# A change to a kernel

A Trainium2 kernel in raw Bass. Each change is traced through the code before it is run; then its result is given, and at the end why.

## The inputs

From the reference program:

~~~python
kernel_name = 'mk_macaron_d1_jaxref_r8_1e8380'
~~~

The reference program's inputs, by name, type and shape:

~~~text
L0_attn_x: float32 [32, 256, 128]
L0_attn_in_w1: float32 [512, 128]
L0_attn_conv_w1: float32 [256, 1, 4]
L0_attn_conv_b1: float32 [256]
L0_attn_xp_w1: float32 [40, 256]
L0_attn_dtp_w1: float32 [256, 8]
L0_attn_dtp_b1: float32 [256]
L0_attn_A_log1: float32 [256, 16]
L0_attn_Dvec1: float32 [256]
L0_attn_out_w1: float32 [128, 256]
L0_attn_in_w2: float32 [512, 128]
L0_attn_conv_w2: float32 [256, 1, 4]
L0_attn_conv_b2: float32 [256]
L0_attn_xp_w2: float32 [40, 256]
L0_attn_dtp_w2: float32 [256, 8]
L0_attn_dtp_b2: float32 [256]
L0_attn_A_log2: float32 [256, 16]
L0_attn_Dvec2: float32 [256]
L0_attn_out_w2: float32 [128, 256]
L0_ffn_gate_w: float32 [8, 128]
L0_ffn_wg: float32 [8, 512, 128]
L0_ffn_wu: float32 [8, 512, 128]
L0_ffn_wd: float32 [8, 128, 512]
~~~

## The kernel

This version passes the check below. Parts that the changes do not touch are left out, as marked.

~~~python
from contextlib import ExitStack
import concourse.bass as bass
from concourse import mybir
F32 = mybir.dt.float32
F32R = mybir.dt.float32r
I32 = mybir.dt.int32
U32 = mybir.dt.uint32
ALU = mybir.AluOpType
ACT = mybir.ActivationFunctionType
AX_X = mybir.AxisListType.X
P = 128
DMA = 16
# ... lines 13 to 21 left out
POOL_AT = {"rstd": 1, "du": 9}
ACT_AT = {"xn": 3.0, "silus": 2.0, "xnT": 6.5, "hi": 3.5, "BT": 8.0, "parts": 8.5, "ln": 9.0, "gT": 12.0,
    "duT0": 12.5, "duT1": 14.5, "res": 13.5}
PE_AT = {"z": 3.0, "skip": 4, "xdbl": 4.5, "xt": 6.0, "BT": 8.0, "dt": 8.5, "gT": 11.5, "out0": 12.5,
    "out1": 12.5, "duT0": 12.5, "duT1": 14.0}
CONV_AT = {0.0: (0, 3, 1), 0.6: (1, 0, 1), 1.6: (1, 1, 1), 2.0: (1, 2, 2), 14.0: (0, 0, 2), 15.0: (0, 2, 1)}
# ... lines 28 to 41 stand in the diff
    whole, part = divmod(n, NSTATE)
    return (u + whole) * len(POOL_UNITS) + sum(m < part for m in POOL_UNITS)
def on_pool(n):
    return n % NSTATE in POOL_UNITS
def on_turn(n):
    return n % NSTATE in TURNED_UNITS
# ... lines 48 to 52 left out
def vector_before(u, n):
    whole, part = divmod(n, NSTATE)
    mine = [m for m in range(NSTATE) if m not in POOL_UNITS and m not in TURNED_UNITS]
    return (u + whole) * len(mine) + sum(m < part for m in mine)
# ... lines 57 to 62 left out
def wait(eng, sem, value):
    if isinstance(value, int) and value <= 0:
        return
    eng.wait_ge(sem, value)
def macaron_kernel(nc, x, gateT, wgT, wuT, wdT, inT, xpT, dtpT, chan, outT, ident, tri, e_rank,
                   e_reset, tile_rank, dest, pad, out):
    T, D = x.shape
    L = 256
    NT = T // P
    NP = T // (2 * L)
    E = gateT.shape[1]
    I = wgT.shape[1] // E
# ... lines 75 to 77 left out
    NS = 16
# ... lines 79 to 83 left out
    S = 2
    W = S * L
    G = 4
    NG = NT // G
    HT = 2
    TP = HT * P
    TILES = -(-(2 * T + E * (TP - 1)) // TP)
    TILES = -(-TILES // 4) * 4
    assert D == P and C == 2 and I == 512 and W == 512 and NG == NP and NG % 2 == 0
    CONV, CB, DTB, DSK, ALOG = 0, 4, 5, 6, 7
    xn_rows = nc.dram_tensor("token_rows", [T, D], F32, kind="Internal").ap()
    rows = nc.dram_tensor("state_rows", [2, 2 * NS, W], F32, kind="Internal").ap()
    yt = nc.dram_tensor("token_outputs", [2 * T + 4 * TP, D], F32, kind="Internal").ap()
    with ExitStack() as ctx:
# ... lines 98 to 101 left out
        X = sb("X", [P, NT, D])
# ... lines 103 to 119 left out
        slot_out = sb("slot_out", [P, TILES * HT], U32)
        slot_token = sb("slot_token", [P, TILES * HT], I32)
# ... lines 122 to 132 left out
        wt = sb("wt", [P, 2, NT])
# ... lines 134 to 151 left out
        def carve(at, n):
            return buf[:, at:at + n]
        xin = carve(0, 4 * HT * D).rearrange("p (b h d) -> p b h d", h=HT, d=D)
        x_hi = parts[:, 0:2 * TP].rearrange("p (b d) -> p b d", d=TP)
        x_lo = parts[:, 2 * TP:4 * TP].rearrange("p (b d) -> p b d", d=TP)
        w_hi = parts[:, 4 * TP:4 * TP + 4 * I].rearrange("p (b w) -> p b w", w=2 * I)
        w_lo = parts[:, 4 * TP + 4 * I:].rearrange("p (b w) -> p b w", w=2 * I)
        wd_e = carve(1040, 4 * IC * D).rearrange("p (b w) -> p b w", w=IC * D)
        sg = carve(3088, 2 * 2 * TP).rearrange("p (b w) -> p b w", w=2 * TP)
        hid = carve(4112, 2 * IC * TP).rearrange("p (b w) -> p b w", w=IC * TP)
# ... lines 162 to 168 stand in the diff
        shift_all = carve(3 * G * P, NT)
        before = carve(3 * G * P + NT, P)
        part_of = carve(13872, 2 * NT)
        col_of = carve(14000, 2 * NT)
# ... lines 173 to 178 stand in the diff
        LG = carve(11312, NT * E).rearrange("p (t e) -> p t e", e=E)
        O12 = carve(11824, 2 * E * NT).rearrange("p (k e t) -> p k e t", k=2, e=E)
        MK = carve(12848, E * NT).rearrange("p (e t) -> p e t", e=E)
        CS = carve(13360, E * NT)
        ST = carve(13872, NT * 6).rearrange("p (t k) -> p t k", k=6)
        tc8 = buf[0:1, 14256:14256 + TILES * E].rearrange("p (t e) -> p t e", e=E)
        assert 14256 + TILES * E <= BUF
        y_pre = wd_sb[:, 0:Y_BUFS * G * 2, :].rearrange("p (b t k) d -> p b t k d", t=G, k=2)
        duT = wd_sb[:, Y_BUFS * G * 2:, :].rearrange("p (q c) d -> p q (c d)", c=C)
        assert E * IC == Y_BUFS * G * 2 + G * C
        y_in = carve(0, 8 * G * D).rearrange("p (b t k d) -> p b t k d", t=G, k=2, d=D)
        SLi = carve(11040, 2 * NT).bitcast(I32)
        SLp = carve(11168, 2 * NT).bitcast(I32)
        dA = over[:, 0:R * CW].rearrange("p (b c s t) -> p b c s t", b=R, c=C, s=S)
        hs = carve(0, R * CW).rearrange("p (b w) -> p b w", b=R)
        hC = carve(R * CW, R * CW).rearrange("p (b w) -> p b w", b=R)
        Cs = carve(2 * R * CW, R * W).rearrange("p (b w) -> p b w", b=R)
        rest = R * (2 * CW + W)
        prod = carve(rest, 2 * CW).rearrange("p (b w) -> p b w", b=2)
        Bs = carve(rest + 2 * CW, 2 * W).rearrange("p (b w) -> p b w", b=2)
        tmp = over[:, R * CW:(R + 1) * CW]
        xnT = carve(rest + 3 * CW, 2 * W).rearrange("p (b s t) -> p b s t", b=2, s=S)
        gat = carve(rest + 4 * CW, CW)
        assert rest + 5 * CW + 2 * KW * DI == BUF and 14256 + TILES * E <= BUF - 2 * KW * DI
        tapW = carve(BUF - 2 * KW * DI, 2 * KW * DI).rearrange("p (r j d) -> p r j d", r=2, j=KW)
        tap_diag = carve(BUF - 2 * KW * DI, 2 * KW * DI).rearrange("p (k j d) -> p k j d", k=2 * C, j=KW)
        BCs = [sb(f"BCs{r}", [ROWS, W], F32R) for r in (0, 1)]
        bc_out = sb("bc_out", [BC, W])
        BT = I1[:, :, :].rearrange("p r (q n) -> p r q n", n=NS)
# ... lines 208 to 214 left out
        bank = [pairs[i // 2][:, (i % 2) * 512:(i % 2 + 1) * 512] for i in range(8)]
        B_bank = bank[2:4]
        def turned_bank(n, c):
            last = (vector_before(0, n) - 1) % 2
            return B_bank[last if c else 1 - last]
        def half_in(n, b):
            return 1 if b == (vector_before(0, n) - 1) % 2 else 0
        names = """
# ... lines 223 to 232 stand in the diff
        s = {n: sem(n) for n in names}
        block = ctx.enter_context(nc.Block())
        @block.sync
        def _(sp):
            for dst, src in [(id_sb[:, :], ident), (tri_sb[:, :], tri), (gate_sb[:, :], gateT),
                             (rank_sb[:, :], e_rank), (er_sb[:, :], e_reset), (tn_sb[:, :], tile_rank),
                             (dest_sb[:, :, :], dest)]:
                sp.dma_start(dst, src).then_inc(s["loaded_s"], DMA)
            for j in range(4):
                t0, t1 = j * NT // 4, (j + 1) * NT // 4
                sp.dma_start(X[:, t0:t1, :], x[t0 * P:t1 * P, :].rearrange("(t p) d -> p t d", p=P)
                             ).then_inc(s[f"loaded_x{j}"], DMA)
            def store_tokens(m, g):
                sp.wait_ge(s["xn_done"], m * NG + g + 1)
                sp.wait_ge(s["xn_act"], m * NG + g + 1)
                sp.dma_start(xn_rows[g * G * P:(g + 1) * G * P, :].rearrange("(t p) d -> p t d", p=P),
                             rowsN[:, g % ROW_BUFS, :, :]).then_inc(s[f"xn_stored{g % ROW_BUFS}"], DMA)
            for g in range(NG):
                store_tokens(0, g)
            sp.wait_ge(s["dtp_zeroed"], 1)
            for dst, src in [(in_sb[:, :, :], inT.rearrange("r p n -> p r n")),
# ... lines 254 to 258 left out
                sp.dma_start(dst, src).then_inc(s["loaded_m"], DMA)
            for k in range(2 * C):
                sp.dma_start(dtp_sb[BC + RK:BC + RK + 1, k // C, (k % C) * P:(k % C + 1) * P],
                             chan[k // C, :, k % C, DTB:DTB + 1].rearrange("p n -> n p"),
                             allow_slow_non_contiguous=True).then_inc(s["loaded_m"], DMA)
            def outputs_there(m):
                for b in range(4):
                    sp.wait_ge(s[f"st{b}"], (m + 1) * TILES // 4 * HT * DMA)
# ... lines 267 to 269 left out
            def load_early(g):
                wait(sp, s["comb_done"], g - Y_BUFS + 1)
                sp.dma_start(y_pre[:, g % Y_BUFS, :, :, :], y_rows(g)).then_inc(s[f"y_pre{g % Y_BUFS}"], DMA)
            for g in range(MIDDLE):
                load_early(g)
            def store_rows(u, r):
                sp.wait_ge(s["bc_copied"], u + 1)
                sp.dma_start(rows[r, :, :], bc_out[:, :]).then_inc(s["bc_stored"], DMA)
            def fetch_C(u, r, n):
                if n == 0:
                    sp.wait_ge(s["bc_stored"], (u + 1) * DMA)
                    sp.sem_inc(s["fetch_turn"], 1)
                wait(sp, s["hC_ready"], u * NS + n + 1 - R)
                sp.dma_start(Cs[:, n % R, :], rows[r, NS + n:NS + n + 1, :].broadcast_to([P, W])
                             ).then_inc(s[f"C_in{n % R}"], DMA)
            def fetch_B(u, r, n):
                turn = pool_before(u, n)
                if n == POOL_UNITS[0]:
                    sp.wait_ge(s["bc_stored"], (u + 1) * DMA)
                    sp.sem_inc(s["fetch_turn"], 1)
                wait(sp, s["pool_mul_done"], turn - 1)
                sp.dma_start(Bs[:, turn % 2, :], rows[r, n:n + 1, :].broadcast_to([P, W])
                             ).then_inc(s[f"B_in{turn % 2}"], DMA)
            def pair_rows(p, last):
                for r in range(2):
                    u = p * 2 + r
                    for n in range(NS):
# ... lines 297 to 305 left out
                        if n == SP_AT["rows"] and not (last and r == 1):
                            store_rows(u + 1, 1 - r)
                        if r == 1 and n == SP_AT["rows"] and MIDDLE + Y_BUFS + p < NG:
                            load_early(MIDDLE + Y_BUFS + p)
# ... lines 310 to 313 left out
            for g in range(MIDDLE, MIDDLE + Y_BUFS):
# ... lines 315 to 319 left out
            for g in range(NG):
                store_tokens(1, g)
            sp.wait_ge(s["gated"], 2 * NP)
            sp.dma_start(wg_sb, wgT).then_inc(s["loaded_w"], DMA)
            sp.dma_start(wu_sb, wuT).then_inc(s["loaded_w"], DMA)
            sp.wait_ge(s["scaled_done"], turned_before(2 * NP, 0))
            sp.wait_ge(s["comb_done"], NG)
            sp.dma_start(wd_sb[:, :, :], wdT).then_inc(s["loaded_w"], DMA)
            outputs_there(1)
            for g in range(NG + 3):
# ... lines 330 to 339 stand in the diff
        @block.gpsimd
        def _(pool):
            pool.memset(ones_sb[:, :], 1.0).then_inc(s["consts"], 1)
            pool.memset(half[:, :], -0.5).then_inc(s["consts"], 1)
            pool.memset(dtp_sb[:, :, :], 0.0).then_inc(s["dtp_zeroed"], 1)
            pool.dma_start(pad_sb[:, :], pad).then_inc(s["pad_in"], DMA)
            moment_steps = [0]
            def then(ins):
                moment_steps[0] += 1
                ins.then_inc(s["moment"], 1)
                pool.wait_ge(s["moment"], moment_steps[0])
            def moe(m):
                def moments(c):
                    q = slice(CHUNKS[c] * G, CHUNKS[c + 1] * G)
                    pool.wait_ge(s["stats_done"], m * NG + CHUNKS[c + 1])
                    pool.tensor_tensor(mean[:, q], ST[:, q, 1], ST[:, q, 4], ALU.add)
                    pool.tensor_tensor(SLf[:, 0, q], ST[:, q, 2], ST[:, q, 5], ALU.add)
                    then(pool.tensor_tensor(ve[:, q], ST[:, q, 1], ST[:, q, 4], ALU.subtract))
                    pool.tensor_scalar(mean[:, q], mean[:, q], 0.5, None, ALU.mult)
                    then(pool.tensor_tensor(ve[:, q], ve[:, q], ve[:, q], ALU.mult))
                    pool.tensor_scalar(SLf[:, 0, q], SLf[:, 0, q], 1.0 / D, EPS, ALU.mult, ALU.add)
                    then(pool.tensor_scalar(ve[:, q], ve[:, q], 0.25, None, ALU.mult))
                    then(pool.tensor_tensor(ve[:, q], ve[:, q], SLf[:, 0, q], ALU.add))
                    pool.tensor_tensor(rs[:, q], ve[:, q], half[:, q], ALU.pow).then_inc(s["rstd_done"], 1)
                for c in range(len(CHUNKS) - 1):
                    moments(c)
                NBATCH = 2 * NT // NB
                for k in range(NBATCH):
                    pool.wait_ge(s["is_col"], m * NBATCH + k + 1)
                    wait(pool, s["hot_pe"], m * NBATCH + k - 1)
                    pool.tensor_tensor(hot_col[:, k % 2, 0:POOL_B, :], is_col[:, k % 2, 0:POOL_B, :],
                                       dest1[:, k * NB:k * NB + POOL_B].unsqueeze(2).broadcast_to([P, POOL_B, COLS]),
                                       ALU.mult).then_inc(s["hot_pool"], 1)
                def get_tokens(i):
                    wait(pool, s["turned_pe"], m * TILES + i - 3)
                    pool.sem_inc(s["out_turn"], 1)
                    for h in range(HT):
                        pool.indirect_dma_start(
                            out=xin[:, i % 4, h, :], out_offset=None, in_=xn_rows[:, :],
                            in_offset=bass.IndirectOffsetOnAxis(ap=slot_token[:, i * HT + h:i * HT + h + 1], axis=0)
                        ).then_inc(s[f"xin{i % 4}"], DMA)
                def put_outputs(i):
                    pool.wait_ge(s["yo_act"], m * TILES + i + 1)
                    pool.sem_inc(s["out_turn"], 1)
                    for h in range(HT):
                        pool.indirect_dma_start(
                            out=yt[:, :], out_offset=bass.IndirectOffsetOnAxis(
                                ap=slot_out[:, i * HT + h:i * HT + h + 1], axis=0),
                            in_=yo[:, i % 4, h, :], in_offset=None).then_inc(s[f"st{i % 4}"], DMA)
                for b in range(ROW_BUFS):
                    pool.wait_ge(s[f"xn_stored{b}"], (m + 1) * NG // ROW_BUFS * DMA)
# ... lines 391 to 398 left out
            def rstd(p):
                pool.wait_ge(s["dve_norm"], done(DVE_NORM, "aggr", p))
                pool.sem_inc(s["rstd_turn"], 1)
                pool.tensor_scalar(ve[:, G:2 * G], MV[:, :, 0], -1.0, None, ALU.mult)
                pool.tensor_scalar(ve[:, 0:G], MV[:, :, 1], EPS, None, ALU.add).then_inc(s["vareps_pre"], 1)
# ... lines 404 to 406 left out
                pool.tensor_tensor(shift[:, :], ve[:, G:2 * G], rs[:, 0:G], ALU.mult).then_inc(s["shift_pre"], 1)
            def product(p, r, n):
# ... lines 409 to 417 left out
                pool.tensor_tensor(prod[:, k, :].rearrange("p (c w) -> p c w", c=C),
                                   du[r].rearrange("p (c w) -> p c w", c=C),
                                   Bs[:, k, :].unsqueeze(1).broadcast_to([P, C, W]),
                                   ALU.mult).then_inc(s["pool_mul_done"], 1)
            def times_C(p, r, n):
# ... lines 423 to 428 left out
                pool.tensor_tensor(hC[:, b, :].rearrange("p (c w) -> p c w", c=C),
                                   hs[:, b, :].rearrange("p (c w) -> p c w", c=C),
                                   Cs[:, b, :].unsqueeze(1).broadcast_to([P, C, W]),
                                   ALU.mult).then_inc(s["hC_ready"], 1)
# ... lines 433 to 442 left out
            def size_times_input(p, r):
                pool.wait_ge(s["dve_pre"], done(DVE_PRE, f"delta{r}", p))
                pool.tensor_tensor(du[r], delta[r], xc[r], ALU.mult).then_inc(s["du_done"], 1)
            rstd(0)
            size_times_input(0, 0)
            pair(0, True, False)
            for p in range(1, NP - 1):
# ... lines 450 to 455 stand in the diff
            seq = [0]
            def chain(ins, name="route_dve", count=0):
                if name == "route_dve":
                    seq[0] += 1
                    count = seq[0]
                ins.then_inc(s[name], 1)
                dve.wait_ge(s[name], count)
# ... lines 463 to 466 left out
            iota = bank[5][:, 0:COLS]
            def moe(m):
                def stats(g):
                    for t in range(G):
                        ins = V.bn_stats(ST[:, bass.ds(g * G + t, 1), :], X[:, bass.ds(g * G + t, 1), :])
                    ins.then_inc(s["stats_done"], 1)
# ... lines 473 to 481 left out
                if m == 1:
                    dve.wait_ge(s["xt_pre"], NP)
# ... lines 484 to 488 left out
                V.tensor_scalar(before[:, :], tri_sb[:, :], 1.0, None, ALU.subtract).then_inc(s["before_done"], 1)
# ... lines 490 to 492 left out
                ins.then_inc(s["gate_spread"], 1)
                def normalise_for_logits(g):
                    wait(dve, s["xt_done"], m * NG + g + 1 - ROW_BUFS)
                    wait(dve, s[f"xn_stored{g % ROW_BUFS}"], (m * NG + g) // ROW_BUFS * DMA)
                    for t in range(ACT_TILES, G):
                        at = g * G + t
                        ins = V.tensor_scalar(rowsN[:, g % ROW_BUFS, t, :], X[:, at, :], mean[:, at:at + 1],
                                              rs[:, at:at + 1], ALU.subtract, ALU.mult)
# ... lines 501 to 506 stand in the diff
                    dve.wait_ge(s["pad_in"], DMA)
                    chain(V.tensor_scalar(pad_out, pad_out, float(P), pad_sb[:, 0:1], ALU.mult, ALU.add))
                    chain(V.tensor_scalar(pad_out, pad_out, 1.0, None, ALU.add))
                    if m == 0:
                        chain(V.tensor_scalar(dest1, dest1, 1.0, None, ALU.add))
                def choose(q):
                    dve.wait_ge(s["logits_act"], m * 4 + q + 1)
                    ts = slice(q * NT // 4, (q + 1) * NT // 4)
                    shape = [P, E, NT // 4]
                    LGq, LGe = LG[:, ts, :], LG[:, ts, :].rearrange("p t e -> p e t")
                    ranks = rank_sb[:, :].unsqueeze(2).broadcast_to(shape)
                    for k in range(2):
                        one = O12[:, k, :, ts]
                        chain(V.tensor_reduce(best[:, k, ts], LGq, AX_X, ALU.max))
                        chain(V.tensor_tensor(one, LGe, best[:, k, ts].unsqueeze(1).broadcast_to(shape), ALU.is_equal))
                        chain(V.tensor_tensor(one, one, ranks, ALU.mult))
                        chain(V.tensor_reduce(I1[:, k, ts], one.rearrange("p e t -> p t e"), AX_X, ALU.max))
                        chain(V.tensor_tensor(one, ranks, I1[:, k, ts].unsqueeze(1).broadcast_to(shape), ALU.is_equal))
                        if k == 0:
                            chain(V.scalar_tensor_tensor(out=LGq, in0=one.rearrange("p e t -> p t e"), scalar=-3e38,
                                                         in1=LGq, op0=ALU.mult, op1=ALU.add))
                    chain(V.tensor_tensor(MK[:, :, ts], O12[:, 0, :, ts], O12[:, 1, :, ts], ALU.add), "mask_done",
# ... lines 529 to 533 left out
                for c in range(NCH):
# ... lines 535 to 538 left out
                    dve.wait_ge(s["rstd_done"], m * NCH + c + 1)
                    q = slice(CHUNKS[c] * G, CHUNKS[c + 1] * G)
                    V.scalar_tensor_tensor(out=shift_all[:, q], in0=mean[:, q], scalar=-1.0, in1=rs[:, q],
                                           op0=ALU.mult, op1=ALU.mult).then_inc(s["shift_all_done"], 1)
# ... lines 543 to 548 left out
                chain(V.tensor_tensor(SLf[:, 0, :], best[:, 1, :], best[:, 0, :], ALU.subtract), "diff_done", m + 1)
                dve.wait_ge(s["route_act"], m + 1)
                chain(V.tensor_scalar(SLf[:, 0, :], SLf[:, 1, :], 1.0, None, ALU.add))
                chain(V.reciprocal(SLf[:, 0, :], SLf[:, 0, :]))
                chain(V.tensor_scalar(wt[:, 0, :], SLf[:, 0, :], 0.5, None, ALU.mult))
                chain(V.tensor_tensor(wt[:, 1, :], wt[:, 0, :], SLf[:, 1, :], ALU.mult))
                dve.wait_ge(s["route_pe"], 4 * (m + 1))
                tot = bank[7][:, 0:E * NT]
                chain(V.tensor_tensor_scan(CS[:, :], er_sb[:, :], tot, 0.0, ALU.mult, ALU.add))
                CS3 = CS[:, :].rearrange("p (e t) -> p e t", e=E)
                chain(V.tensor_scalar(cnti[:, 0, :], CS3[:, :, NT - 1], float(TP - 1), None, ALU.add))
                chain(V.tensor_scalar(cnti[:, 1, :], cnti[:, 0, :], TP.bit_length() - 1, None, ALU.logical_shift_right))
                chain(V.tensor_copy(cnt[:, 0, :], cnti[:, 1, :]))
                chain(V.tensor_tensor_scan(cnt[:, 1, :], ones_sb[:, 0:E], cnt[:, 0, :], 0.0, ALU.mult, ALU.add))
                chain(V.tensor_tensor(cnt[:, 2, :], cnt[:, 1, :], cnt[:, 0, :], ALU.subtract))
                chain(V.tensor_scalar(cnt[:, 3, :], cnt[:, 2, :], float(TP), None, ALU.mult))
                chain(V.tensor_tensor(CS[:, :], CS[:, :], bank[2][:, 0:E * NT], ALU.add))
                chain(V.tensor_tensor(CS3, CS3, cnt[:, 3, :].unsqueeze(2).broadcast_to([P, E, NT]), ALU.add))
                for k in range(2):
                    chain(V.tensor_tensor(O12[:, k, :, :], O12[:, k, :, :], CS3, ALU.mult))
# ... lines 569 to 588 stand in the diff
                chain(V.tensor_reduce(tef[:, :], tc8[:, :, :], AX_X, ALU.add))
                chain(V.tensor_scalar(te[:, :], tef[:, :], float(E - 1), None, ALU.min), "experts_done", m + 1)
                slots = bank[4][:, 0:COLS]
                dve.wait_ge(s["hot_pe"], (m + 1) * NBATCH)
                V.tensor_scalar(slot_token[:, :], slots, 1.0, -1.0, ALU.max, ALU.add)
                chain(V.tensor_scalar(empty, slots, 0.5, None, ALU.is_lt))
                V.tensor_scalar(slot_token[:, :], slot_token[:, :], 1, None, ALU.logical_shift_right)
                chain(V.tensor_tensor(empty, empty, pad_out, ALU.mult))
                chain(V.scalar_tensor_tensor(out=slot_out[:, :], in0=slots, scalar=-1.0, in1=empty,
                                             op0=ALU.add, op1=ALU.add), "ids_ready", m + 1)
# ... lines 599 to 605 left out
                def low_w(i, q, e):
# ... lines 607 to 611 left out
                    wait(dve, s["down_pe"], m * TILES + i - 3)
                    V.tensor_copy(wd_e[:, q, :].rearrange("p (c d) -> p c d", d=D),
                                  wd_sb[:, bass.ds(e * IC, IC), :]).then_inc(s["wlo_dve"], 1)
                def hidden(i, b, h):
                    H = 2 * (m * TILES + i) + h
                    dve.wait_ge(s["silu_act"], H + 1)
                    dve.wait_ge(s["up_pe"], H + 1)
                    wait(dve, s["down_pe"], m * TILES + i - 1)
                    V.tensor_tensor(hid[:, b, h * 2 * TP:(h + 1) * 2 * TP], sg[:, h, :], bank[2 + h][:, :],
                                    ALU.mult).then_inc(s["hid_dve"], 1)
# ... lines 622 to 639 left out
            def combine(m, g, rows):
                for k in range(2):
                    for t in range(G):
                        xt = X[:, bass.ds(g * G + t, 1), :].rearrange("p t d -> p (t d)")
                        ins = V.scalar_tensor_tensor(out=xt, in0=rows[:, t, k, :], scalar=wt[:, k, bass.ds(g * G + t, 1)],
                                                     in1=xt, op0=ALU.mult, op1=ALU.add)
                    ins.then_inc(s["comb_done" if k else "comb_first"], 1)
                    if k == 0:
                        dve.wait_ge(s["comb_first"], m * NG + g + 1)
            moe(0)
            def combine_early(g):
                dve.wait_ge(s[f"y_pre{g % Y_BUFS}"], (g // Y_BUFS + 1) * DMA)
# ... lines 652 to 673 left out
            V.tensor_scalar(negA[:, :, :, :], negA[:, :, :, :], -1.0, None, ALU.mult).then_inc(s["negA_done"], 1)
# ... lines 675 to 677 left out
            for b in range(4):
                dve.wait_ge(s[f"st{b}"], TILES // 4 * HT * DMA)
            chain(V.memset(dA[:, :, :, :, 0:1], 0.0))
            def layernorm(p):
                wait(dve, s["act_norm"], done(ACT_NORM, "xn", p - 1))
                dve.wait_ge(s["comb_done"], p + 1)
# ... lines 684 to 686 left out
                ins.then_inc(s["dve_norm"], 1)
                dve.wait_ge(s["dve_norm"], done(DVE_NORM, "stats", p))
# ... lines 689 to 691 left out
                ins.then_inc(s["dve_norm"], 1)
# ... lines 693 to 696 left out
            def step_size(p, r):
                dve.wait_ge(s["act_pre"], done(ACT_PRE, f"ln{r}", p))
                V.scalar_tensor_tensor(out=delta[r], in0=pairs[3][:, :], scalar=0.0, in1=tmp, op0=ALU.max,
                                       op1=ALU.add).then_inc(s["dve_pre"], 1)
# ... lines 701 to 706 left out
            def product(p, r, n):
# ... lines 708 to 712 left out
                for c in range(C):
                    wait(dve, s[f"scan_done{c}"], N)
                    V.tensor_tensor(bank[c], du[r][:, c * W:(c + 1) * W], B_bank[vector_before(0, n) % 2], ALU.mult).then_inc(s["mul_done"], 1)
            def scan(p, r, n):
# ... lines 717 to 720 left out
                if on_pool(n):
                    turn = pool_before(u, n)
                    dve.wait_ge(s["pool_mul_done"], turn + 1)
                    for c in range(C):
                        dve.wait_ge(s[f"dP_ready{c}"], turn + 1)
                        for q in range(S):
                            w = slice(c * W + q * L, c * W + (q + 1) * L)
                            ins = V.tensor_tensor_scan(hs[:, b, w], bank[c][:, q * L:(q + 1) * L],
                                                       prod[:, turn % 2, w], 0.0, ALU.mult, ALU.add)
# ... lines 730 to 732 left out
                for c in range(C):
                    w = slice(c * W, (c + 1) * W)
# ... lines 735 to 740 left out
                    V.tensor_tensor_scan(hs[:, b, w], dA[:, b, c, :, :].rearrange("p s t -> p (s t)"),
                                         source, 0.0, ALU.mult, ALU.add).then_inc(s[f"scan_done{c}"], 1)
            def pair(p, first, last):
                for r in range(2):
# ... lines 745 to 747 left out
                    for n in range(NS):
# ... lines 749 to 758 left out
                        if n + 0.5 == DVE_AT["sum"] and r == 1 and MIDDLE + p < NG:
                            combine_early(MIDDLE + p)
# ... lines 761 to 764 left out
                        if n + 0.5 == DVE_AT["size"]:
                            step_size(pv, rv)
                        if r == 0 and not last and n + 0.5 == DVE_AT["stats"]:
                            layernorm(p + 1)
            combine_early(0)
            layernorm(0)
# ... lines 771 to 790 stand in the diff
            A = nc.scalar
            def moe(m):
                def evacuate(g):
                    act.wait_ge(s["xt_done"], m * NG + g + 1)
                    wait(act, s["lT_pe"], m * NG + g - 1)
                    A.activation(xnTr[:, g % 2, :], bank[g % 2], ACT.Copy).then_inc(s["xnT_done"], 1)
                def normalise_rows(g):
                    act.wait_ge(s["shift_all_done"], m * (len(CHUNKS) - 1) + chunk_of(g) + 1)
                    wait(act, s["xt_done"], m * NG + g + 1 - ROW_BUFS)
                    wait(act, s[f"xn_stored{g % ROW_BUFS}"], (m * NG + g) // ROW_BUFS * DMA)
                    for t in range(ACT_TILES):
                        at = g * G + t
                        ins = A.activation(rowsN[:, g % ROW_BUFS, t, :], X[:, at, :], ACT.Identity,
                                           bias=shift_all[:, at:at + 1], scale=rs[:, at:at + 1])
                    ins.then_inc(s["xn_act"], 1)
                def copy_logitsT(q):
                    act.wait_ge(s["lT_pe"], (m * 4 + q + 1) * G)
                    wait(act, s["lback_pe"], m * 4 + q - 1)
                    A.activation(logitsT[:, q % 2, :], bank[4 - q % 2], ACT.Copy).then_inc(s["lT_act"], 1)
                def copy_logits(q):
                    act.wait_ge(s["lback_pe"], m * 4 + q + 1)
                    A.activation(LG[:, q * 4 * G:(q + 1) * 4 * G, :].rearrange("p (j t) e -> p j t e", j=4),
                                 bank[6].rearrange("p (t j e) -> p j t e", t=G, j=4)[:, :, :, 0:E],
                                 ACT.Copy).then_inc(s["logits_act"], 1)
# ... lines 815 to 821 left out
                for g in range(NG):
                    evacuate(g)
                    if g + 2 < NG:
# ... lines 825 to 834 left out
                act.wait_ge(s["diff_done"], m + 1)
                A.activation(SLf[:, 1, :], SLf[:, 0, :], ACT.Exp).then_inc(s["route_act"], 1)
                NBATCH = 2 * NT // NB
                for k in range(NBATCH):
                    act.wait_ge(s["is_col"], m * NBATCH + k + 1)
                    wait(act, s["hot_pe"], m * NBATCH + k - 1)
                    for j in range(POOL_B, NB):
# ... lines 842 to 847 stand in the diff
                    wait(act, s["up_pe"], 2 * (m * TILES + i) - 2)
                    A.activation(x_hi[:, b, :], bank[6][:, 0:TP], ACT.Copy).then_inc(s["xhi_act"], 1)
                def expert_of(i):
                    return act.value_load(te[0:1, bass.ds(i, 1)], min_val=0, max_val=E - 1)
                def high_w(i, b, e):
                    wait(act, s["up_pe"], 2 * (m * TILES + i) - 2)
                    wait(act, s["wlo_dve"], m * TILES + i - 1)
                    for k, w in ((0, wg_sb), (1, wu_sb)):
                        ins = A.activation(w_hi[:, b, k * I:(k + 1) * I], w[:, bass.ds(e * I, I)], ACT.Copy)
                    ins.then_inc(s["whi_act"], 1)
                def silu(i, h):
                    H = 2 * (m * TILES + i) + h
                    act.wait_ge(s["gate_pe"], H + 1)
                    wait(act, s["hid_dve"], H - 1)
                    A.activation(sg[:, h, :], bank[h][:, :], ACT.Silu).then_inc(s["silu_act"], 1)
                def copy_out(i, q, k):
                    act.wait_ge(s["down_pe"], m * TILES + i + 1)
                    wait(act, s[f"st{q}"], (m * (TILES // 4) + k) * HT * DMA)
                    A.activation(yo[:, q, :, :], bank[7][:, 0:HT * D].rearrange("p (h d) -> p h d", h=HT),
                                 ACT.Copy).then_inc(s["yo_act"], 1)
# ... lines 868 to 889 left out
            A.activation(negA[:, :, :, :], ch[:, :, :, ALOG:ALOG + NS], ACT.Exp).then_inc(s["expA_done"], 1)
# ... lines 891 to 893 left out
            def normalise(p):
                act.wait_ge(s["shift_pre"], p + 1)
                wait(act, s["xt_pre"], p)
                for t in range(G):
                    ins = A.activation(xn4[:, t, :], X[:, bass.ds(p * G + t, 1), :].rearrange("p t d -> p (t d)"),
                                       ACT.Identity, bias=shift[:, t:t + 1], scale=rs[:, t:t + 1])
                ins.then_inc(s["act_norm"], 1)
            def copy_gated(u):
                for h in range(2):
                    act.wait_ge(s["gT_pe"], 2 * u + h + 1)
                    A.activation(gat[:, h * W:(h + 1) * W], bank[6 + h], ACT.Copy).then_inc(s["gT_done"], 1)
            def normT(p):
                act.wait_ge(s["xt_pre"], p + 1)
                wait(act, s["pe_pre"], done(PE_PRE, "z1_1", p - 1))
                src = bank[7].rearrange("p (s t) -> p s t", s=S)
                A.activation(xnT[:, 0, :, :], src, ACT.Copy).then_inc(s["act_norm"], 1)
                A.activation(xnT[:, 1, :, ::-1], src, ACT.Copy).then_inc(s["act_norm"], 1)
# ... lines 911 to 920 left out
            def split_hi(p, r):
# ... lines 922 to 924 left out
                A.activation(bc_out[:, :], bank[6][0:BC, :], ACT.Copy).then_inc(s["bc_copied"], 1)
# ... lines 926 to 936 left out
            def residual(u, p):
                act.wait_ge(s["pe_post"], 2 * u + 2)
                A.activation(X[:, p * G:(p + 1) * G, :], bank[6].rearrange("p (t d) -> p t d", t=G),
                             ACT.Copy).then_inc(s["res_done"], 1)
            def decay(p, r, n):
                u = p * 2 + r
                wait(act, s["scan_done1"], u * NS + n + 1 - R)
                if n == 0:
                    act.wait_ge(s["dve_pre"], done(DVE_PRE, f"delta{r}", p))
                for c in range(C):
                    ins = A.activation(dA[:, n % R, c, :, 1:],
                                       delta[r][:, c * W:(c + 1) * W].rearrange("p (s t) -> p s t", s=S)[:, :, 1:],
                                       ACT.Exp, scale=negA[:, r, c, n:n + 1])
                ins.then_inc(s["dA_ready"], 1)
            def decay_to_bank(p, r, n):
                u = p * 2 + r
                for c in range(C):
                    act.wait_ge(s[f"scan_done{c}"], u * NS + n - 1)
                    A.activation(bank[c], delta[r][:, c * W:(c + 1) * W], ACT.Exp,
                                 scale=negA[:, r, c, n:n + 1]).then_inc(s[f"dP_ready{c}"], 1)
            def columns_of_B(u):
                act.wait_ge(s["BT_pe"], u + 1)
                A.activation(BT[:, u % 2, :, :], bank[7][:, 0:G * NS].rearrange("p (q n) -> p q n", n=NS),
                             ACT.Copy).then_inc(s["BT_done"], 1)
            def copy_duT(u, k):
# ... lines 962 to 964 left out
                A.activation(duT[:, 2 * k:2 * k + 2, :], bank[7].rearrange("p (q d) -> p q d", q=2),
                             ACT.Copy).then_inc(s["duT_done"], 1)
            def scale_by_B(u, n):
# ... lines 968 to 970 left out
                for q in range(G):
                    ins = A.activation(scaled[:, turned_before(u, n) % 2, q, :], duT[:, q, :], ACT.Copy,
                                       scale=BT[:, u % 2, q, n:n + 1])
# ... lines 974 to 1002 left out
            def pair(p, first, last):
                for r in range(2):
                    pv, rv = (p, 1) if r == 0 else (p + 1, 0)
                    prep = not (last and r == 1)
                    for n in range(NS):
# ... lines 1008 to 1010 left out
                        if n + DECAY_LEAD < NS:
                            if not on_pool(n + DECAY_LEAD):
                                decay(p, r, n + DECAY_LEAD)
                        elif prep and not on_pool(n + DECAY_LEAD - NS):
                            decay(pv, rv, n + DECAY_LEAD - NS)
                        beside(p, r, n + 0.5, first, last)
            normalise(0)
            normT(0)
            silus(0, 0)
            split_hi(0, 0)
# ... lines 1021 to 1030 stand in the diff
                pair(p, False, False)
# ... lines 1032 to 1037 stand in the diff
            pe.wait_ge(s["loaded_s"], 7 * DMA)
            pe.wait_ge(s["consts"], 2)
            def moe(m):
                def turn(g):
                    pe.wait_ge(s["xn_done"], m * NG + g + 1)
                    pe.wait_ge(s["xn_act"], m * NG + g + 1)
                    wait(pe, s["xnT_done"], m * NG + g - 1)
                    for t in range(G):
                        ins = M.transpose(bank[g % 2][:, t * P:(t + 1) * P], rowsN[:, g % ROW_BUFS, t, :], id_sb[:, :])
                    ins.then_inc(s["xt_done"], 1)
                def logits(g):
                    q, j = g // 4, g % 4
                    pe.wait_ge(s["xnT_done"], m * NG + g + 1)
                    if j == 0:
                        wait(pe, s["lT_act"], m * 4 + q - 1)
                    M.matmul(bank[4 - q % 2], gate_pad[:, j, :], xnTr[:, g % 2, :],
                             start=(j == 0), stop=(j == 3)).then_inc(s["lT_pe"], 1)
                def turn_logits(q):
                    pe.wait_ge(s["lT_act"], m * 4 + q + 1)
# ... lines 1057 to 1061 left out
                    ins.then_inc(s["lback_pe"], 1)
                def rank(q):
                    pe.wait_ge(s["mask_done"], m * 4 + q + 1)
                    ts = slice(q * NT // 4, (q + 1) * NT // 4)
# ... lines 1066 to 1070 left out
                M.matmul(bank[5][:, P:COLS], ones_sb[:, :], tri_sb[:, 0:COLS - P], start=True, stop=False)
                M.matmul(bank[5][:, P:COLS], ones_sb[:, :], ones_sb[:, 0:COLS - P], start=False,
                         stop=True).then_inc(s["iota_done"], 1)
                pe.wait_ge(s["gate_spread"], m + 1)
                pe.wait_ge(s["before_done"], m + 1)
                turn(0)
                for g in range(NG):
                    if g + 1 < NG:
                        turn(g + 1)
                    logits(g)
                    if g % 4 == 0 and g:
                        turn_logits(g // 4 - 1)
                turn_logits(3)
                for q in range(4):
                    rank(q)
                NBATCH = 2 * NT // NB
# ... lines 1087 to 1093 stand in the diff
                    ins.then_inc(s["hot_pe"], 1)
                pe.wait_ge(s["experts_done"], m + 1)
                pe.wait_ge(s["loaded_w"], (3 + 3 * m) * DMA)
                def turn_slots(i, q, k):
                    pe.wait_ge(s[f"xin{q}"], (m * (TILES // 4) + k + 1) * HT * DMA)
                    wait(pe, s["xlo_dve"], m * TILES + i)
                    for h in range(HT):
                        ins = M.transpose(bank[6][:, h * P:(h + 1) * P], xin[:, q, h, 0:D], id_sb[:, :])
                    ins.then_inc(s["turned_pe"], 1)
                def product(bk, b, at):
                    for c in range(2):
                        cols = slice(at + c * P, at + (c + 1) * P)
# ... lines 1106 to 1109 left out
                def gate(i, b, h):
# ... lines 1111 to 1114 left out
                    wait(pe, s["silu_act"], H - 1)
                    product(bank[h], b, h * 2 * P).then_inc(s["gate_pe"], 1)
                def up(i, b, h):
                    wait(pe, s["hid_dve"], 2 * (m * TILES + i) + h - 1)
                    product(bank[2 + h], b, I + h * 2 * P).then_inc(s["up_pe"], 1)
                def down(i, b, q):
                    pe.wait_ge(s["hid_dve"], 2 * (m * TILES + i) + 2)
                    wait(pe, s["yo_act"], m * TILES + i)
                    for h in range(HT):
# ... lines 1124 to 1127 left out
                    ins.then_inc(s["down_pe"], 1)
# ... lines 1129 to 1146 left out
            pe.wait_ge(s["yo_act"], TILES)
            pe.wait_ge(s["loaded_m"], 10 * DMA)
            def turn_norm(p):
                pe.wait_ge(s["act_norm"], done(ACT_NORM, "xn", p))
# ... lines 1151 to 1154 left out
                ins.then_inc(s["xt_pre"], 1)
            def convolve(p, r, c, j0, taps):
                if j0 == 0:
                    pe.wait_ge(s["act_norm"], done(ACT_NORM, "xnTrev", p))
# ... lines 1159 to 1228 left out
            def turn_B(u):
                pe.wait_ge(s["bc_copied"], u + 1)
                pe.wait_ge(s["act_pre"], done(ACT_PRE, f"z1_{u % 2}", u // 2))
                pe.wait_ge(s["act_norm"], done(ACT_NORM, "xnTrev", min((u + 1) // 2, NP - 1)))
# ... lines 1233 to 1364 left out
def kernel(**inputs):
# ... lines 1366 to 1370 left out
    T, D = x.shape[0] * x.shape[1], x.shape[2]
    wg, wu, wd = a["ffn_wg"], a["ffn_wu"], a["ffn_wd"]
    E, I, _ = wg.shape
    NT, IC = T // P, I // P
    NS, RK = a["attn_A_log1"].shape[1], a["attn_dtp_w1"].shape[1]
# ... lines 1376 to 1385 left out
    tiles = -(-(-(-(2 * T + E * (2 * P - 1)) // (2 * P))) // 4) * 4
# ... lines 1387 to 1420 left out
~~~

## The check

Each version is built for the chip and then run in the instruction-level simulator with its race detector on. The run must end, and the outputs must be finite and agree with the reference within bounds. A version can fail by a data race, a semaphore race, a deadlock, NaN or inf, wrong values, a read of memory that it has not written, or a refusal by the build. The simulator fills memory that was never written with NaN and refuses most reads of bytes that still belong to an earlier tile.

## Change 1, to the kernel above

~~~diff
--- before.py
+++ after.py
@@ -28,14 +28,15 @@
 SUM_AT = {6: (0, 1, 2), 7: (3, 4), 9: (5, 6), 11: (7, 8), 12: (9,), 13: (10,), 15: (11,), 16: (12, 13), 18: (14,
     15)}
 SP_AT = {"rows": 8}
-EARLY, MIDDLE, Y_BUFS = 9, 12, 3
+EARLY, MIDDLE, Y_BUFS = 11, 12, 3
 NSTATE = 16
 POOL_UNITS = (3, 9, 15)
 TURNED_UNITS = (2, 4, 6, 8, 10, 12, 14)
 SCALE_AT = {0.5: (0, 4), 1.5: (0, 6), 3.0: (0, 8), 6.0: (0, 10), 9.0: (0, 12), 12.0: (0, 14), 15.5: (1, 2)}
 MUL_AT = {0: 3, 4: 9, 11: 15}
 FETCH_C, FETCH_B, DECAY_LEAD = 3, 7, 3
-ACT_TILES = 2
+DVE_SECOND = 1
+ACT_TILES = 3
 ROW_BUFS = 8
 CHUNKS = (0, 1, 4, 8, 12, 16)
 def pool_before(u, n):
@@ -162,7 +163,7 @@
         yo = carve(6160, 4 * HT * D).rearrange("p (b h d) -> p b h d", h=HT, d=D)
         rowsN = carve(6656, ROW_BUFS * G * D).rearrange("p (b t d) -> p b t d", t=G, d=D)
         xnTr = carve(2048, 2 * G * P).rearrange("p (b d) -> p b d", d=G * P)
-        COLS, NB, POOL_B = TILES * HT, 8, 6
+        COLS, NB, POOL_B, PART_B = TILES * HT, 8, 5, 6
         EP = P // G
         gate_pad = carve(0, G * P).rearrange("p (j c) -> p j c", c=P)
         logitsT = carve(G * P, 2 * G * P).rearrange("p (b c) -> p b c", b=2)
@@ -173,6 +174,7 @@
         dest1 = dest_sb[:, :, :].rearrange("p t k -> p (t k)")
         pad_out = carve(10752, COLS)
         empty = carve(10896, COLS)
+        lanes = carve(10896, P)
         hot_part = carve(0, 2 * NB * P).rearrange("p (b j c) -> p b j c", j=NB, c=P)
         is_col = carve(2048, 2 * NB * COLS).rearrange("p (b j c) -> p b j c", j=NB, c=COLS)
         hot_col = carve(4352, 2 * NB * COLS).rearrange("p (b j c) -> p b j c", j=NB, c=COLS)
@@ -223,10 +225,10 @@
             fetch_turn rstd_turn out_turn aggr_turn loaded_x0 loaded_x1 loaded_x2 loaded_x3 loaded_s loaded_m
             loaded_w pad_in y_pre0 y_pre1 y_pre2 y_in0 y_in1 y_in2 y_in3 consts xn_stored0 xn_stored1 xn_stored2 xn_stored3 xn_stored4 xn_stored5 xn_stored6 xn_stored7 iota_done
             hot_pe hot_part is_col hot_pool hot_act ids_ready
-            gate_spread shift_all_done xn_act lT_pe lT_act lback_pe stats_done dve_norm act_norm xt_pre rstd_done xn_done moment before_done xt_done xnT_done
+            gate_spread shift_all_done xn_act lT_pe lT_act lback_pe stats_done dve_norm act_norm xt_pre rstd_done xn_done moment parts_known hot_apart before_done xt_done xnT_done
             logit_done logits_act route_dve route_pe route_act xin0 xin1 xin2
             xin3 st0 st1 st2 st3 turned_pe xhi_act xlo_dve whi_act wlo_dve gate_pe up_pe
-            silu_act hid_dve down_pe yo_act comb_done comb_first stored diff_done mask_done slots_done
+            silu_act hid_dve down_pe yo_act comb_done comb_first comb_weighed comb_pool stored diff_done mask_done slots_done
             experts_done expA_done dtp_zeroed diag_ready taps_spread taps_ready parts_ready skip_ready gT_pe gT_done BT_pe BT_done duT_pe duT_done scaled_done turned0 turned1 gated du_done dve_pre
             act_pre pe_pre vareps_pre rstd_pre shift_pre res_done pe_post negA_done bcB_ready bc_copied bc_stored C_in0 C_in1 C_in2 C_in3 B_in0 B_in1 dA_ready
             dP_ready0 dP_ready1 mul_done pool_mul_done scan_done0 scan_done1 hC_ready y_done""".split()
@@ -330,10 +332,12 @@
                 if g < NG:
                     if g >= 4:
                         sp.wait_ge(s["comb_done"], NG + g - 3)
+                        sp.wait_ge(s["comb_pool"], g - 3)
                     sp.dma_start(y_in[:, g % 4, :, :, :], y_rows(g)).then_inc(s[f"y_in{g % 4}"], DMA)
                 if g >= 3:
                     h = g - 3
                     sp.wait_ge(s["comb_done"], NG + h + 1)
+                    sp.wait_ge(s["comb_pool"], h + 1)
                     sp.dma_start(out[h * G * P:(h + 1) * G * P, :].rearrange("(t p) d -> p t d", p=P),
                                  X[:, h * G:(h + 1) * G, :]).then_inc(s["stored"], DMA)
             sp.wait_ge(s["stored"], NG * DMA)
@@ -450,6 +454,14 @@
                 pair(p, False, False)
             pair(NP - 1, False, True)
             moe(1)
+            def add_second(g):
+                tiles = slice(g * G + DVE_SECOND, (g + 1) * G)
+                pool.wait_ge(s["comb_weighed"], g + 1)
+                pool.wait_ge(s["comb_first"], NG + g + 1)
+                pool.tensor_tensor(X[:, tiles, :], X[:, tiles, :], y_in[:, g % 4, DVE_SECOND:, 1, :],
+                                   ALU.add).then_inc(s["comb_pool"], 1)
+            for g in range(NG):
+                add_second(g)
         @block.vector
         def _(dve):
             V = nc.vector
@@ -501,6 +513,7 @@
                     ins.then_inc(s["xn_done"], 1)
                 def constants():
                     dve.wait_ge(s["iota_done"], m + 1)
+                    chain(V.tensor_copy(lanes, iota[:, 0:P]))
                     chain(V.tensor_copy(slot_token[:, :], iota))
                     chain(V.tensor_scalar(slot_token[:, :], slot_token[:, :], 7, None, ALU.bitwise_and))
                     chain(V.tensor_copy(pad_out, slot_token[:, :]))
@@ -569,20 +582,22 @@
                     chain(V.tensor_reduce(SLf[:, k, :], O12[:, k, :, :].rearrange("p e t -> p t e"), AX_X, ALU.add))
                 chain(V.tensor_copy(SLi.rearrange("p (t k) -> p t k", k=2), SLf[:, :, :].rearrange("p k t -> p t k")))
                 chain(V.tensor_scalar(SLp, SLi, P - 1, None, ALU.bitwise_and))
-                chain(V.tensor_copy(part_of, SLp))
+                chain(V.tensor_copy(part_of, SLp), "parts_known", m + 1)
                 chain(V.tensor_scalar(SLp, SLi, P.bit_length() - 1, None, ALU.logical_shift_right))
                 chain(V.tensor_copy(col_of, SLp))
                 NBATCH = 2 * NT // NB
                 for k in range(NBATCH):
                     js = slice(k * NB, (k + 1) * NB)
                     wait(dve, s["hot_pool"], m * NBATCH + k - 1)
-                    wait(dve, s["hot_act"], m * NBATCH + k - 1)
+                    wait(dve, s["hot_act"], 2 * (m * NBATCH + k - 1))
                     V.tensor_tensor(is_col[:, k % 2, :, :], iota.unsqueeze(1).broadcast_to([P, NB, COLS]),
                                     col_of[:, js].unsqueeze(2).broadcast_to([P, NB, COLS]),
                                     ALU.is_equal).then_inc(s["is_col"], 1)
                     wait(dve, s["hot_pe"], m * NBATCH + k - 1)
-                    V.tensor_tensor(hot_part[:, k % 2, :, :], iota[:, 0:P].unsqueeze(1).broadcast_to([P, NB, P]),
-                                    part_of[:, js].unsqueeze(2).broadcast_to([P, NB, P]),
+                    mine = slice(k * NB, k * NB + PART_B)
+                    V.tensor_tensor(hot_part[:, k % 2, 0:PART_B, :],
+                                    iota[:, 0:P].unsqueeze(1).broadcast_to([P, PART_B, P]),
+                                    part_of[:, mine].unsqueeze(2).broadcast_to([P, PART_B, P]),
                                     ALU.is_equal).then_inc(s["hot_part"], 1)
                 chain(V.tensor_tensor(tc8[:, :, :], tn_sb[:, :].unsqueeze(2).broadcast_to([1, TILES, E]),
                                       cnt[0:1, 1, :].unsqueeze(1).broadcast_to([1, TILES, E]), ALU.is_ge))
@@ -771,20 +786,28 @@
             for g in range(1, EARLY):
                 combine_early(g)
             split_lo(0, 0)
+            step_size(0, 0)
             for g in range(EARLY, MIDDLE):
                 combine_early(g)
-            step_size(0, 0)
             product(0, 0, 0)
             pair(0, True, False)
             for p in range(1, NP - 1):
                 pair(p, False, False)
             pair(NP - 1, False, True)
             moe(1)
-            def combine_group(g, b, k):
-                dve.wait_ge(s[f"y_in{b}"], (k + 1) * DMA)
-                combine(1, g, y_in[:, b, :, :, :])
+            def combine_last(g):
+                rows = y_in[:, g % 4, :, :, :]
+                dve.wait_ge(s[f"y_in{g % 4}"], (g // 4 + 1) * DMA)
+                for k, mine in ((0, range(G)), (1, range(DVE_SECOND))):
+                    for t in mine:
+                        at = g * G + t
+                        ins = V.scalar_tensor_tensor(out=X[:, at, :], in0=rows[:, t, k, :], scalar=wt[:, k, at:at + 1],
+                                                     in1=X[:, at, :], op0=ALU.mult, op1=ALU.add)
+                    ins.then_inc(s["comb_done" if k else "comb_first"], 1)
+                    if k == 0:
+                        dve.wait_ge(s["comb_first"], NG + g + 1)
             for g in range(NG):
-                combine_group(g, g % 4, g // 4)
+                combine_last(g)
             dve.wait_ge(s["comb_done"], 2 * NG)
         @block.scalar
         def _(act):
@@ -842,6 +865,15 @@
                         ins = A.activation(hot_col[:, k % 2, j, :], is_col[:, k % 2, j, :], ACT.Copy,
                                            scale=dest1[:, k * NB + j:k * NB + j + 1])
                     ins.then_inc(s["hot_act"], 1)
+                    act.wait_ge(s["parts_known"], m + 1)
+                    for j in range(PART_B, NB):
+                        at = k * NB + j
+                        ins = A.activation(hot_part[:, k % 2, j, :], lanes, ACT.Abs, scale=-1.0,
+                                           bias=part_of[:, at:at + 1])
+                    ins.then_inc(s["hot_apart"], 1)
+                    act.wait_ge(s["hot_apart"], m * NBATCH + k + 1)
+                    A.activation(hot_part[:, k % 2, PART_B:, :], hot_part[:, k % 2, PART_B:, :], ACT.Relu, scale=-1.0,
+                                 bias=1.0).then_inc(s["hot_act"], 1)
                 act.wait_ge(s["experts_done"], m + 1)
                 def high_x(i, b):
                     act.wait_ge(s["turned_pe"], m * TILES + i + 1)
@@ -1021,10 +1053,12 @@
             columns_of_B(0)
             softplus_parts(0, 0)
             log1pexp(0, 0)
+            for n in range(2):
+                decay(0, 0, n)
             for k in range(2):
                 copy_duT(0, k)
             scale_by_B(0, TURNED_UNITS[0])
-            for n in range(DECAY_LEAD):
+            for n in range(2, DECAY_LEAD):
                 decay(0, 0, n)
             pair(0, True, False)
             for p in range(1, NP - 1):
@@ -1032,6 +1066,15 @@
             pair(NP - 1, False, True)
             copy_gated(2 * NP - 1)
             moe(1)
+            def weigh_second(g):
+                act.wait_ge(s[f"y_in{g % 4}"], (g // 4 + 1) * DMA)
+                for t in range(DVE_SECOND, G):
+                    at = g * G + t
+                    ins = A.activation(y_in[:, g % 4, t, 1, :], y_in[:, g % 4, t, 1, :], ACT.Copy,
+                                       scale=wt[:, 1, at:at + 1])
+                ins.then_inc(s["comb_weighed"], 1)
+            for g in range(NG):
+                weigh_second(g)
         @block.tensor
         def _(pe):
             M = nc.tensor
@@ -1087,7 +1130,7 @@
                 for k in range(NBATCH):
                     pe.wait_ge(s["hot_part"], m * NBATCH + k + 1)
                     pe.wait_ge(s["hot_pool"], m * NBATCH + k + 1)
-                    pe.wait_ge(s["hot_act"], m * NBATCH + k + 1)
+                    pe.wait_ge(s["hot_act"], 2 * (m * NBATCH + k + 1))
                     for j in range(NB):
                         ins = M.matmul(bank[4][:, 0:COLS], hot_part[:, k % 2, j, :], hot_col[:, k % 2, j, :],
                                        start=(k == 0 and j == 0), stop=(k == NBATCH - 1 and j == NB - 1))
~~~

### Trace

1. The diff in order.
   - Constants: `EARLY` 9→11, `DVE_SECOND = 1`, `ACT_TILES` 2→3, `POOL_B` 6→5, `PART_B` = 6.
   - `lanes = carve(10896, P)`, at the start of `empty`.
   - Semaphores `parts_known`, `hot_apart`, `comb_weighed`, `comb_pool`.
   - SP: two `comb_pool` waits around the `y_in` reload and the output store.
   - Pool: `add_second` on X and `y_in`.
   - DVE: a copy into `lanes`; `part_of` signals `parts_known`; the `hot_act` wait is doubled; `hot_part` covers j 0..5; `step_size(0, 0)` moves; `combine_last` replaces `combine_group`.
   - ACT: Abs and Relu write `hot_part` j 6..7; decays 0 and 1 come before `copy_duT`; `weigh_second` is added.
   - PE: the `hot_act` wait is doubled.

2. Sizes. `turn_logits(3)` and four groups per q give NG = 16, so NT = 64 and T = 8192. `pad_out` at 10752 and `empty` at 10896 agree with COLS = 144, so TILES = 72. `lanes` is 10896..11024. `empty` ends at 11040, where `SLi` starts, and `rowsN` is 6656..10752. The only printed moe name sharing bytes with `lanes` is `empty`.

3. Can `empty` destroy `lanes` too early? DVE writes `empty` after `dve.wait_ge(s["hot_pe"], (m + 1) * NBATCH)`. Each PE batch waits `hot_act` at `2 * (m * NBATCH + k + 1)`, whose second increment comes from the Relu that follows the Abs reading `lanes`. All ACT reads therefore finish first. In round m = 1, `lanes` also lies in old `prod` slot 0 (10240..11264, taking R = 4 from the four `C_in` semaphores). Closed.

4. Who fills `lanes`? `chain(V.tensor_copy(lanes, iota[:, 0:P]))`, after `iota_done`. Its chain wait precedes the routing that raises `parts_known`, and ACT does `act.wait_ge(s["parts_known"], m + 1)` before Abs. Round 0 waits for 1 and round 1 for 2, with one increment per round. The extra chain call bumps the Python counter `seq`, and the renamed `part_of` call leaves it alone, so later chain counts stay consistent.

5. Does the ACT pair give the one-hot? Abs gives |part − lane|. Relu of 1 − that value is 1 at equality and 0 at any integer distance of 1 or more. The Trainium skill's ScalarE page gives func(scale·in + bias) with scale and bias as immediates or per-partition pointers, and lists abs and relu among the fillers in every table set. Both operands are SBUF. The in-place Relu reads what Abs wrote, and `act.wait_ge(s["hot_apart"], m * NBATCH + k + 1)` stands between them. Legal and finite.

6. Slot reuse in `hot_part`. Slot 0 j 6..7 is 768..1024; slot 1 is 1792..2048. At k = 0, slot 0 lies over `logitsT` (512..1536). Could PE still read that? ACT waits `is_col`, raised by DVE after `choose`, which waited `logits_act`; that in turn follows `lback_pe`. At k = 2 ACT waits `hot_pe` ≥ 1, so batch 0 has left slot 0. At k = 15, `hot_pe` ≥ 14 covers batch 13 in slot 1. In round 1 the values are offset by 16. Closed by the existing `wait(act, s["hot_pe"], ...)`.

7. The doubled semaphore. ACT raises `hot_act` twice per batch, always in order. PE at k = 0 waits 2, at k = 15 waits 32, and in round 1 waits 34 to 64. DVE rewriting `is_col` at k = 2 waits 2·1 = 2, which covers ACT's batch 0 reads. Could the extra Relu form a ring? Relu k needs `is_col` k+1, `hot_pe` k−1 and `parts_known`, which DVE raises before the loop. PE k needs only batch k items. No ring.

8. Work splits. Pool takes hot_col `0:5` and ACT takes `range(POOL_B, NB)` = 5..7. DVE parts 0..5 join ACT's 6..7. For rows, ACT takes t 0..2 and DVE t = 3; both loops are non-empty, so each `ins` exists and the once-per-group increments stay. Coverage is complete.

9. Does EARLY = 11 starve the loads? `load_early(11)` waits `comb_done` ≥ 9, now reached inside the first DVE loop. Group 10 needs its own load, which waits for 8. SP then moves on no later in program order than before. `step_size(0, 0)` now precedes group 11's combine; its `act_pre` wait is fed by `log1pexp(0, 0)`, placed on ACT before any decay. The internal waits of the startup helpers are partly left out; the printed ones name no combine count for group 11.

10. Early decays. ACT's decay 0 waits `dve_pre` for delta0, and DVE's `step_size(0, 0)` needs only ACT's earlier ln step. `copy_duT` now stands behind two decays, and no printed wait of decay 0 or 1 needs the duT copies: `scan_done1` targets are 0 + 1 − 4 and 2 − 4, both skipped. The column-0 memset of `dA` was chained on DVE earlier, and the decays write columns 1 onward in order 0, 1, 2. No ring found.

11. Final combine, group 0. DVE waits `y_in0` ≥ 16, adds k = 0 for four tiles, raises `comb_first` to 17, waits for 17, then adds k = 1 for t = 0 and raises `comb_done` to 17. ACT scales t 1..3, k = 1 in place, disjoint from every DVE read. Pool waits `comb_weighed` ≥ 1 and `comb_first` ≥ 17, then adds [P, 3, 128] into X tiles 1..3 while DVE touches only tile 0. All Pool operands are SBUF. Group 9 uses slot 1 with `y_in1` ≥ 48, `comb_first` 26 and `comb_weighed` 10; group 15 ends at 32 and 16.

12. Who wrote `wt` before ACT reads it? DVE chains, before `experts_done`, and ACT waits `experts_done` at m + 1 inside moe(1). Can the reload at g = 4 overwrite slot 0 early? SP waits `comb_done` ≥ 17 and `comb_pool` ≥ 1, and `comb_pool` implies ACT finished and passed its `y_in0` wait. So neither waiter on `y_in0` can meet the second DMA's increments. The store of h = 0 waits `comb_done` 17 and `comb_pool` 1, covering tile 0 and tiles 1..3; h = 15 waits 32 and 16.

13. Forecast. Nothing traced leaves an unordered access, a miscount or an unwritten read. The riskiest new access is Pool's read-modify-write of X tiles 1..3 beside DVE, closed by `pool.wait_ge(s["comb_first"], NG + g + 1)` and the disjoint tile ranges. Residual doubt rests on unprinted startup helpers around the moved `step_size` and decays. The version is expected to pass.

Verdict before the run: it passes the check (chance of passing: 86 in 100).

### Result

The version passed the check.

## Why change 1 passed

A near version failed with a data race:

~~~text
PsumBankConflict: PSUM bank conflict (core 0): Activation READ(bank4_5) and the earlier DVE READ(bank4_5) both use PSUM bank 5, partitions 0-31, and nothing orders them: the earlier instruction is DVE instruction #174 and engine Activation is only synchronized with DVE instructions through #171.
Prior Instruction I-7218 : DVE TensorTensor out=[dt.float32@buf_set+1024:[[17408, 128], [1, 768]]] in=[dt.float32@bank4_5_set+512:[[1024, 128], [0, 6], [1, 128]], dt.float32@buf_set+13880:[[17408, 128], [1, 6], [0, 128]]] op=AluOpType.is_equal  update:S[hot_part]++1
[cut]
~~~

From that version to this one:

~~~diff
--- before.py
+++ after.py
@@ -175,4 +175,5 @@
         pad_out = carve(10752, COLS)
         empty = carve(10896, COLS)
+        lanes = carve(10896, P)
         hot_part = carve(0, 2 * NB * P).rearrange("p (b j c) -> p b j c", j=NB, c=P)
         is_col = carve(2048, 2 * NB * COLS).rearrange("p (b j c) -> p b j c", j=NB, c=COLS)
@@ -513,4 +514,5 @@
                 def constants():
                     dve.wait_ge(s["iota_done"], m + 1)
+                    chain(V.tensor_copy(lanes, iota[:, 0:P]))
                     chain(V.tensor_copy(slot_token[:, :], iota))
                     chain(V.tensor_scalar(slot_token[:, :], slot_token[:, :], 7, None, ALU.bitwise_and))
@@ -867,5 +869,5 @@
                     for j in range(PART_B, NB):
                         at = k * NB + j
-                        ins = A.activation(hot_part[:, k % 2, j, :], bank[5][:, 0:P], ACT.Abs, scale=-1.0,
+                        ins = A.activation(hot_part[:, k % 2, j, :], lanes, ACT.Abs, scale=-1.0,
                                            bias=part_of[:, at:at + 1])
                     ins.then_inc(s["hot_apart"], 1)
~~~

The easiest place to break was the new ACT share of `hot_part`. ACT now builds j 6..7 while DVE builds j 0..5 from `iota`, which is `bank[5][:, 0:COLS]` in PSUM. This version gives ACT a copy in SBUF: `chain(V.tensor_copy(lanes, iota[:, 0:P]))`, and Abs reads `lanes`. The chain's wait, followed by `parts_known` and `act.wait_ge(s["parts_known"], m + 1)`, orders the copy before the read. `empty`, on the same bytes, is written only after the `hot_pe` wait that closes the round.

The near version let Abs read `bank[5][:, 0:P]`. Its message names that Activation read and DVE's TensorTensor `is_equal`, the write of `hot_part` with out [1, 768], six tiles of 128. Both use bank 5, partitions 0-31, and "nothing orders them". ACT's waits on `is_col` and `parts_known` order it after DVE's `is_col` write of its own batch and after `part_of`, not against DVE's later reads of `iota`, so Activation was synchronized only through #171 and not #174. The rule stands in the message and in the Trainium skill's PSUM page: two engines on one bank and quadrant collide, reads against reads included. In this version ACT leaves bank 5 alone in that loop, and its reads of `lanes` in SBUF may overlap DVE's reads of `iota`.

The trace in hindsight. The forecast was right. Steps 3 to 5 carry it: `lanes` is filled, ordered and kept until ACT's reads end. They do not state that the copy exists to keep ACT off PSUM bank 5, and step 13 instead names "Pool's read-modify-write of X tiles 1..3" as the riskiest access; the near run shows bank 5 was the fragile place. Step 9 misleads with "now" at "`load_early(11)` waits `comb_done` ≥ 9, now reached inside the first DVE loop": the count 11 − 3 + 1 = 9 is right, but `range(1, EARLY)` reached 9 combines with EARLY = 9 too, so nothing is new there. Steps 9 and 10 rested partly on left-out startup helpers; the pass settles their deadlock doubt in the simulator. The chip was not run.

To carry over. When part of an elementwise job moves to a second engine, check whether a shared constant operand sits in PSUM: two unordered reads of one bank and quadrant already conflict. An SBUF copy needs its write ordered before the new reader and its bytes kept until that reader ends.
